# A change to a kernel

A Trainium2 kernel in Tile for eight cores. Each change is traced through the code before it is run; then its result is given, and at the end why.

## The inputs

From the reference program:

~~~python
kernel_name = 'mk_sandwich_d1_jaxref_r8_5f4898'
~~~

The reference program's inputs, by name, type and shape, before any split over the cores:

~~~text
L0_attn_hidden_states: bfloat16 [8, 256, 256]
L0_attn_in_proj_w: bfloat16 [10304, 256]
L0_attn_conv_w: bfloat16 [6144, 4]
L0_attn_conv_b: bfloat16 [6144]
L0_attn_dt_bias: bfloat16 [64]
L0_attn_A_log: bfloat16 [64]
L0_attn_D: bfloat16 [64]
L0_attn_norm_w: bfloat16 [4096]
L0_attn_out_proj_w: bfloat16 [256, 4096]
L0_ffn_gate_w: bfloat16 [8, 256]
L0_ffn_expert_fc1: bfloat16 [8, 176, 256]
L0_ffn_expert_fc2: bfloat16 [8, 176, 256]
L0_ffn_expert_proj: bfloat16 [8, 256, 176]
L0_ffn_shared_fc1: bfloat16 [704, 256]
L0_ffn_shared_fc2: bfloat16 [704, 256]
L0_ffn_shared_proj: bfloat16 [256, 704]
L0_ffn_shared_gate_w: bfloat16 [1, 256]
~~~

## The kernel

This version passes the check below.

~~~python
import concourse.bass as bass
import concourse.tile as tile
from concourse import mybir
from concourse.masks import make_identity
from concourse.kernels.custom_comms.mesh import (
    tile_mesh_allgather_device,
    tile_mesh_alltoall_device,
)
ACT = mybir.ActivationFunctionType
ALU = mybir.AluOpType
BF = mybir.dt.bfloat16
F32 = mybir.dt.float32
ALL = ("core_a", "core_b", "hbm")
GROUPS = [list(range(8))]
EPS = 1e-5
NB, L, HID = 8, 256, 256
H_LOC, P_HD = 8, 64
CH = H_LOC * P_HD
NPH = 4
BPP = NB // NPH
F_E, F_S = 176, 88
NCH = 17
def input_shard_spec():
    return {
        "L0_attn_dt_bias": (ALL,),
        "L0_attn_A_log": (ALL,),
        "L0_attn_D": (ALL,),
        "L0_attn_norm_w": (ALL,),
        "L0_attn_out_proj_w": (None, ALL),
        "L0_ffn_expert_fc1": (ALL, None, None),
        "L0_ffn_expert_fc2": (ALL, None, None),
        "L0_ffn_expert_proj": (None, ALL, None),
        "L0_ffn_shared_fc1": (ALL, None),
        "L0_ffn_shared_fc2": (ALL, None),
        "L0_ffn_shared_proj": (ALL, None),
    }
def flo(a):
    return min(a * 128, 2112 - 128)
def bc(ap, axis, n):
    a = ap.unsqueeze(axis)
    shape = list(a.shape)
    shape[axis] = n
    return a.to_broadcast(shape)
class Kernel:
    def __init__(self, tc, ins, outs):
        self.tc, self.nc = tc, tc.nc
        self.i = {k.replace("L0_attn_", "").replace("L0_ffn_", ""): v for k, v in ins.items()}
        self.out = outs[0]
    def loads(self):
        nc, i, c = self.nc, self.i, self.cp
        pid = nc.partition_id()
        x = i["hidden_states"]
        self.xin = [c.tile([128, 4, HID], BF, name=f"xin{p}") for p in range(NPH)]
        def load_x(p, eng):
            eng.dma_start(
                out=self.xin[p][:],
                in_=x[BPP * p : BPP * (p + 1)].rearrange("b (j p) c -> p (b j) c", p=128),
            )
        w, cw, cb = i["in_proj_w"], i["conv_w"], i["conv_b"]
        self.wnat = c.tile([128, 10, HID], BF, name="wnat")
        self.wdt_nat = c.tile([8, HID], BF, name="wdt_nat")
        self.cw = c.tile([128, 6, 4], BF, name="cw")
        self.small = c.tile([128, 3, 8], BF, name="small_in")
        load_x(0, nc.sync)
        load_x(1, nc.sync)
        nc.scalar.dma_start(
            out=self.wnat[:, 8:10, :],
            in_=w[8192:10240, :].rearrange("(n r) c -> r n c", n=2)[bass.ds(pid * 128, 128)],
        )
        nc.sync.dma_start(
            out=self.wnat[:, 0:4, :],
            in_=w[bass.ds(4096 + pid * 512, 512), :].rearrange("(a p) c -> p a c", p=128),
        )
        nc.scalar.dma_start(
            out=self.cw[:, 4:6, :],
            in_=cw[4096:6144, :].rearrange("(n r) k -> r n k", n=2)[bass.ds(pid * 128, 128)],
        )
        nc.scalar.dma_start(
            out=self.cw[:, 0:4, :],
            in_=cw[bass.ds(pid * 512, 512), :].rearrange("(a p) k -> p a k", p=128),
        )
        nc.sync.dma_start(out=self.wdt_nat[:], in_=w[bass.ds(10240 + pid * 8, 8), :])
        for n, key in enumerate(("dt_bias", "A_log", "D")):
            nc.scalar.dma_start(out=self.small[:, n, :], in_=i[key][:].partition_broadcast(128))
        nc.sync.dma_start(out=self.brow[0:1, 0:CH], in_=cb[bass.ds(pid * 512, 512)].unsqueeze(0))
        nc.sync.dma_start(
            out=self.brow[0:1, CH : CH + 256].rearrange("o (n r) -> o n r", n=2),
            in_=cb[4096:6144].rearrange("(n r) -> n r", n=2)[:, bass.ds(pid * 128, 128)].unsqueeze(0),
        )
        nc.sync.dma_start(
            out=self.wnat[:, 4:8, :],
            in_=w[bass.ds(pid * 512, 512), :].rearrange("(a p) c -> p a c", p=128),
        )
        for p in range(2, NPH):
            load_x(p, nc.sync)
        self.wo_nat = c.tile([128, 2, CH], BF, name="wo_nat")
        nc.sync.dma_start(
            out=self.wo_nat[:], in_=i["out_proj_w"].rearrange("(a p) c -> p a c", p=128)
        )
        self.nw_in = c.tile([128, 4], BF, name="nw_in")
        nc.sync.dma_start(out=self.nw_in[:], in_=i["norm_w"][:].rearrange("(a p) -> p a", p=128))
        self.fcn = self.work.tile([88, 2, 3, HID], BF, name="rx", bufs=3)
        for w_, (e, s) in enumerate((("expert_fc1", "shared_fc1"), ("expert_fc2", "shared_fc2"))):
            nc.sync.dma_start(
                out=self.fcn[:, w_, 0:2, :], in_=i[e][0].rearrange("(a p) c -> p a c", p=88)
            )
            nc.sync.dma_start(out=self.fcn[:, w_, 2, :], in_=i[s][:, :])
        self.prn = self.work.tile([32, 2112], BF, name="f_hh", bufs=2)
        nc.sync.dma_start(
            out=self.prn[:, 0:1408].rearrange("p (e f) -> p e f", e=8),
            in_=i["expert_proj"].rearrange("e c f -> c e f"),
        )
        nc.sync.dma_start(out=self.prn[:, 1408:2112], in_=i["shared_proj"][:, :])
        self.gnat = c.tile([9, HID], BF, name="gnat")
        nc.sync.dma_start(out=self.gnat[0:8, :], in_=i["gate_w"][:, :])
        nc.sync.dma_start(out=self.gnat[8:9, :], in_=i["shared_gate_w"][:, :])
        self.xres = c.tile([64, NPH, HID], BF, name="xres")
        xr = x.rearrange("(p n) l c -> n l p c", n=2)
        for n in range(2):
            nc.sync.dma_start(
                out=self.xres[32 * n : 32 * n + 32], in_=xr[n][bass.ds(pid * 32, 32)],
            )
    def consts(self):
        nc, c = self.nc, self.cp
        self.mhalf = c.tile([128, 4], F32, name="mhalf")
        nc.vector.memset(self.mhalf[:], -0.5)
        self.ident = c.tile([128, 128], BF, name="ident")
        make_identity(nc, self.ident[:])
        self.RL = c.tile([128, 8, 3, 4, 32], BF, name="RL")
        nc.gpsimd.memset(self.RL[:], 0.0)
        nc.gpsimd.memset(self.RL[:, :, 0, :, 6:9], 1.0)
        nc.gpsimd.memset(self.RL[:, :, 1, :, 0:3], 1.0)
        nc.gpsimd.memset(self.RL[:, :, 2, :, 3:6], 1.0)
        self.hnT = c.tile([128, 2, NB, L], BF, name="hnT")
        self.brow = c.tile([128, CH + 256], BF, name="brow")
        nc.vector.memset(self.brow[:], 0.0)
        self.orow = c.tile([128, 512], BF, name="orow")
        nc.vector.memset(self.orow[:], 0.0)
        nc.vector.memset(self.orow[0:1, :], 1.0)
        self.xraw = c.tile([128, 4, BPP, 3 + L], BF, name="xraw")
        nc.vector.memset(self.xraw[:, :, :, 0:3], 0.0)
        self.bcraw = c.tile([128, 2, BPP, 3 + L], BF, name="bcraw")
        nc.vector.memset(self.bcraw[:, :, :, 0:3], 0.0)
        lnw = c.tile([128, 1], F32, name="lnw")
        nc.scalar.activation(out=lnw[:], in_=self.mhalf[:, 0:1], func=ACT.Exp)
    def consts2(self):
        nc, c = self.nc, self.cp
        self.tri = c.tile([128, 128], F32, name="tri")
        nc.gpsimd.memset(self.tri[:], 1.0)
        nc.gpsimd.affine_select(
            out=self.tri[:], in_=self.tri[:], compare_op=ALU.is_ge, fill=0.0,
            base=0, pattern=[[1, 128]], channel_multiplier=-1,
        )
        self.ones32 = c.tile([128, 128], F32, name="ones32")
        nc.gpsimd.memset(self.ones32[:], 1.0)
        self.negr = c.tile([128, 4, 128], BF, name="negr")
        nc.gpsimd.memset(self.negr[0:32], 0.0)
        nc.gpsimd.affine_select(
            out=self.negr[0:32], in_=self.negr[0:32], compare_op=ALU.is_ge, fill=-1e30,
            base=0, pattern=[[32, 4], [-1, 128]], channel_multiplier=1,
        )
        for q in range(1, 4):
            nc.vector.tensor_copy(out=self.negr[32 * q : 32 * q + 32], in_=self.negr[0:32])
        self.onesb = c.tile([128, 32], BF, name="onesb")
        nc.gpsimd.memset(self.onesb[:], 1.0)
        self.meancol = c.tile([128, 1], BF, name="meancol")
        nc.gpsimd.memset(self.meancol[:], 1.0 / (32 * 4096))
    def consts3(self):
        nc, c = self.nc, self.cp
        self.sel = c.tile([9, 2112], BF, name="sel")
        nc.gpsimd.memset(self.sel[:], 1.0)
        e = self.sel[:, 0:1408]
        nc.gpsimd.affine_select(
            out=e, in_=e, compare_op=ALU.is_ge, fill=0.0, base=0,
            pattern=[[1, 1408]], channel_multiplier=-F_E,
        )
        nc.gpsimd.affine_select(
            out=e, in_=e, compare_op=ALU.is_gt, fill=0.0, base=F_E,
            pattern=[[-1, 1408]], channel_multiplier=F_E,
        )
        s = self.sel[:, 1408:2112]
        nc.gpsimd.affine_select(
            out=s, in_=s, compare_op=ALU.is_ge, fill=0.0, base=-8,
            pattern=[[0, 704]], channel_multiplier=1,
        )
    def small_consts(self):
        nc, c = self.nc, self.cp
        self.negA = c.tile([128, 8], F32, name="negA")
        ea = c.tile([128, 8], F32, name="ea")
        nc.scalar.activation(out=ea[:], in_=self.small[:, 1, :], func=ACT.Exp)
        nc.vector.tensor_scalar_mul(out=self.negA[:], in0=ea[:], scalar1=-1.0)
        self.dtb = c.tile([128, 8], F32, name="dtb")
        nc.vector.tensor_copy(out=self.dtb[:], in_=self.small[:, 0, :])
    def small_consts2(self):
        nc, c = self.nc, self.cp
        dh = c.tile([128, 8], F32, name="dh")
        nc.vector.tensor_scalar_mul(out=dh[:], in0=self.small[:, 2, :], scalar1=0.5)
        self.DI = c.tile([128, 8, 128], BF, name="DI")
        nc.gpsimd.tensor_tensor(
            out=self.DI[:], in0=bc(self.ident[:], 1, 8), in1=bc(dh[:], 2, 128), op=ALU.mult
        )
        self.nw = c.tile([128, 4], F32, name="nw")
        nc.vector.tensor_scalar_mul(out=self.nw[:], in0=self.nw_in[:], scalar1=0.5)
    def wtrans(self, name, src, n, tag, eng):
        nc = self.nc
        t = self.cp.tile([128, 2, n * 128], BF, name=name)
        ps = self.ps.tile([128, 2, n * 128], BF, name="g", bufs=4)
        for k in range(2):
            for a in range(n):
                nc.tensor.transpose(
                    out=ps[:, k, a * 128 : (a + 1) * 128],
                    in_=self.wnat[:, src + a, k * 128 : (k + 1) * 128], identity=self.ident[:],
                )
        eng(out=t[:], in_=ps[:])
        return t
    def conv_taps(self):
        nc, c = self.nc, self.cp
        self.dg = c.tile([128, 6, 4, 128], BF, name="dg")
        for a in (4, 5, 0, 1, 2, 3):
            (nc.gpsimd if a < 4 else nc.vector).tensor_tensor(
                out=self.dg[:, a], in0=bc(self.ident[:], 1, 4), in1=bc(self.cw[:, a, :], 2, 128), op=ALU.mult
            )
    def dt_weights(self):
        nc, c = self.nc, self.cp
        self.wdt = c.tile([128, 2, 8], BF, name="wdt")
        ps = self.ps.tile([128, 2, 8], BF, name="g", bufs=4)
        for k in range(2):
            nc.tensor.transpose(
                out=ps[:, k, :], in_=self.wdt_nat[:, k * 128 : (k + 1) * 128], identity=self.ident[0:8, 0:8]
            )
        nc.vector.tensor_copy(out=self.wdt[:], in_=ps[:])
    def out_weights(self):
        nc, c = self.nc, self.cp
        self.wo = c.tile([128, 4, HID], BF, name="wo")
        ps = self.ps.tile([128, 4, HID], BF, name="g", bufs=4)
        for ct in range(4):
            for a in range(2):
                nc.tensor.transpose(
                    out=ps[:, ct, a * 128 : (a + 1) * 128],
                    in_=self.wo_nat[:, a, ct * 128 : (ct + 1) * 128], identity=self.ident[:],
                )
        for ct in range(4):
            nc.vector.tensor_scalar(
                out=self.wo[:, ct, :], in0=ps[:, ct, :], scalar1=self.nw[:, ct : ct + 1], scalar2=None,
                op0=ALU.mult,
            )
    def ffn_weights(self):
        tc, nc, c = self.tc, self.nc, self.cp
        mE = c.tile([128, 4, F_E], BF, name="mE")
        mS = c.tile([128, 4, F_S], BF, name="mS")
        for w in range(2):
            ps = self.ps.tile([128, 2, 3, 88], BF, name="g", bufs=4)
            for k in range(2):
                for a in range(3):
                    nc.tensor.transpose(
                        out=ps[:, k, a, :], in_=self.fcn[:, w, a, k * 128 : (k + 1) * 128],
                        identity=self.ident[0:88, 0:88],
                    )
            nc.vector.tensor_copy(
                out=mE[:, 2 * w : 2 * w + 2, :], in_=ps[:, :, 0:2, :].rearrange("p k a f -> p k (a f)")
            )
            nc.scalar.copy(out=mS[:, 2 * w : 2 * w + 2, :], in_=ps[:, :, 2, :])
        mP = c.tile([128, NCH, 32], BF, name="mP")
        ps = self.ps.tile([128, NCH, 32], BF, name="g", bufs=4)
        for a in range(NCH):
            nc.tensor.transpose(
                out=ps[:, a, :], in_=self.prn[:, flo(a) : flo(a) + 128], identity=self.ident[0:32, 0:32]
            )
        nc.vector.memset(mP[0:64, NCH - 1, :], 0.0)
        nc.scalar.copy(out=mP[:, 0 : NCH - 1, :], in_=ps[:, 0 : NCH - 1, :])
        nc.vector.tensor_copy(out=mP[64:128, NCH - 1, :], in_=ps[64:128, NCH - 1, :])
        self.gT = c.tile([128, 2, 9], BF, name="gT")
        ps = self.ps.tile([128, 2, 10], BF, name="g", bufs=4)
        for k in range(2):
            nc.tensor.transpose(
                out=ps[:, k, 0:9], in_=self.gnat[:, k * 128 : (k + 1) * 128], identity=self.ident[0:9, 0:9]
            )
        nc.vector.tensor_copy(out=self.gT[:], in_=ps[:, :, 0:9])
        self.fE = c.tile([128, 4, 8, F_E], BF, name="fE")
        self.fS = c.tile([128, 4, 8, F_S], BF, name="fS")
        self.pr = c.tile([128, 8, NCH * 32], BF, name="pr")
        with tc.collective(
            replica_groups=GROUPS, shared_outs=[self.fE[:], self.fS[:], self.pr[:]], sems=1
        ) as cc:
            (recv,) = cc.sems
            n = 0
            for dst, src, pat in (
                (self.fE, mE[:], "R p w f -> S p w R f"),
                (self.fS, mS[:], "R p w f -> S p w R f"),
                (self.pr, mP[:].rearrange("p a c -> p (a c)"), "R p f -> S p R f"),
            ):
                cc.remote_dma_broadcast_einops(dst[:], src, remote_sem=recv, repeat=pat)
                n += 16
            cc.wait_inc(recv, n, acquire=[self.fE[:], self.fS[:], self.pr[:]])
    def rstd(self, out, var):
        nc = self.nc
        n = out.shape[1]
        t = self.work.tile([out.shape[0], n], F32, name=f"rstd{n}", bufs=4)
        nc.vector.tensor_scalar_add(out=t[:], in0=var, scalar1=EPS)
        nc.gpsimd.tensor_tensor(out=out, in0=t[:], in1=self.mhalf[0 : out.shape[0], 0:n], op=ALU.pow)
    def ln_in(self, p):
        nc, w = self.nc, self.work
        st = w.tile([128, 4, 6], F32, name="st", bufs=2)
        mv = w.tile([128, 4, 2], F32, name="mv", bufs=2)
        rs = w.tile([128, 4], F32, name="rs", bufs=2)
        hn = w.tile([128, 4, HID], BF, name="hn", bufs=2)
        xin = self.xin[p]
        for t in range(4):
            nc.vector.bn_stats(out=st[:, t, :], in_=xin[:, t, :])
        for t in range(4):
            nc.vector.bn_aggr(out=mv[:, t, :], in_=st[:, t, :])
        self.rstd(rs[:], mv[:, :, 1])
        yield
        for t in range(4):
            nc.vector.tensor_scalar(
                out=hn[:, t, :], in0=xin[:, t, :], scalar1=mv[:, t, 0:1], scalar2=rs[:, t : t + 1],
                op0=ALU.subtract, op1=ALU.mult,
            )
        yield
        ps = self.ps.tile([128, 2, 4, 128], BF, name="g", bufs=4)
        for k in range(2):
            for t in range(4):
                nc.tensor.transpose(
                    out=ps[:, k, t, :], in_=hn[:, t, k * 128 : (k + 1) * 128], identity=self.ident[:]
                )
        nc.vector.tensor_copy(
            out=self.hnT[:, :, BPP * p : BPP * (p + 1), :],
            in_=ps[:].rearrange("p k (b j) i -> p k b (j i)", b=BPP),
        )
        yield
    def silu2(self, out, ps):
        nc = self.nc
        th = self.work.tile(list(ps.shape), F32, name="th", bufs=3)
        nc.scalar.activation(out=th[:], in_=ps, func=ACT.Tanh, scale=0.5)
        nc.vector.scalar_tensor_tensor(out=out, in0=th[:], scalar=1.0, in1=ps, op0=ALU.add, op1=ALU.mult)
    def gtile(self, p, shape, early=False):
        if early and p == 0:
            return self.ps.tile(shape, F32, name="d", bufs=4)
        return self.ps.tile(shape, F32, name="g", bufs=4)
    def project(self, p, w, lo, early=False):
        ps = self.gtile(p, [128, BPP, L], early)
        for k in range(2):
            self.nc.tensor.matmul(
                out=ps[:], lhsT=w[:, k, lo : lo + 128], rhs=self.hnT[:, k, BPP * p : BPP * (p + 1), :],
                start=(k == 0), stop=(k == 1),
            )
        return ps
    def stage_bc(self, p):
        nc, w = self.nc, self.work
        bcT = self.P[p]["bcT"] = w.tile([128, 2, BPP, L], BF, name="bcT", bufs=2)
        raw = self.bcraw
        for n in range(2):
            ps = self.project(p, self.wbc, n * 128, True)
            nc.scalar.copy(out=raw[:, n, :, 3 : 3 + L], in_=ps[:])
            yield
        for n in range(2):
            ps = self.gtile(p, [128, BPP, L])
            nc.tensor.matmul(
                out=ps[:].rearrange("p b i -> p (b i)"), lhsT=self.brow[:, CH + n * 128 : CH + (n + 1) * 128],
                rhs=self.orow[:], start=True, stop=False,
            )
            for tap in range(4):
                nc.tensor.matmul(
                    out=ps[:], lhsT=self.dg[:, 4 + n, tap], rhs=raw[:, n, :, tap : tap + L], start=False, stop=(tap == 3)
                )
            self.silu2(bcT[:, n], ps[:])
            yield
    def stage_x(self, p):
        nc, w = self.nc, self.work
        xs = self.P[p]["xs"] = w.tile([128, 2, BPP, CH], BF, name="xs", bufs=2)
        raw = self.xraw
        for ct in range(4):
            ps = self.project(p, self.wx, ct * 128, True)
            (nc.vector.tensor_copy if ct % 2 else nc.scalar.copy)(out=raw[:, ct, :, 3 : 3 + L], in_=ps[:])
            yield
        for b in range(BPP):
            for jt in range(2):
                ps = self.gtile(p, [128, 4, 128])
                nc.tensor.matmul(
                    out=ps[:].rearrange("p a c -> p (a c)"), lhsT=self.orow[:, 0:128], rhs=self.brow[:, 0:CH], start=True, stop=False
                )
                for ct in range(4):
                    for tap in range(4):
                        nc.tensor.matmul(
                            out=ps[:, ct], lhsT=raw[:, ct, b, jt * 128 + tap : jt * 128 + tap + 128],
                            rhs=self.dg[:, ct, tap], start=False, stop=(ct == 3 and tap == 3),
                        )
                self.silu2(xs[:, jt, b, :], ps[:].rearrange("p a c -> p (a c)"))
                yield
    def stage_z(self, p):
        sz = self.P[p]["sz"] = self.work.tile([128, 4, BPP, L], BF, name="sz", bufs=2)
        for ct in range(4):
            ps = self.project(p, self.wz, ct * 128)
            self.silu2(sz[:, ct], ps[:])
            yield
    def dt_pair(self, u):
        nc, c, w = self.nc, self.cp, self.work
        nt = 4 * BPP
        ps = self.ps.tile([128, nt, 8], F32, name="g", bufs=4)
        for n in range(2):
            for jt in range(2):
                for b in range(BPP):
                    t = (n * 2 + jt) * BPP + b
                    for k in range(2):
                        nc.tensor.matmul(
                            out=ps[:, t, :],
                            lhsT=self.hnT[:, k, BPP * (2 * u + n) + b, jt * 128 : jt * 128 + 128],
                            rhs=self.wdt[:, k, :], start=(k == 0), stop=(k == 1),
                        )
        sh = [128, nt, 8]
        v = w.tile(sh, F32, name="dt_v", bufs=1)
        nc.vector.tensor_tensor(out=v[:], in0=ps[:], in1=bc(self.dtb[:], 1, nt), op=ALU.add)
        na = w.tile(sh, F32, name="dt_na", bufs=1)
        nc.vector.scalar_tensor_tensor(out=na[:], in0=v[:], scalar=-1.0, in1=v[:], op0=ALU.mult, op1=ALU.min)
        e = w.tile(sh, F32, name="dt_e", bufs=1)
        nc.scalar.activation(out=e[:], in_=na[:], func=ACT.Exp)
        l = w.tile(sh, F32, name="dt_l", bufs=1)
        nc.scalar.activation(out=l[:], in_=e[:], func=ACT.Ln, bias=1.0)
        dt = w.tile(sh, F32, name="dt", bufs=1)
        nc.vector.scalar_tensor_tensor(out=dt[:], in0=v[:], scalar=0.0, in1=l[:], op0=ALU.max, op1=ALU.add)
        dA = self.dA[u] = c.tile(sh, F32, name=f"dA{u}")
        nc.vector.tensor_tensor(out=dA[:], in0=dt[:], in1=bc(self.negA[:], 1, nt), op=ALU.mult)
        dth = self.dth[u] = c.tile(sh, F32, name=f"dth{u}")
        nc.vector.tensor_scalar_mul(out=dth[:], in0=dt[:], scalar1=0.5)
    def decay(self, p):
        nc, w, P = self.nc, self.work, self.P[p]
        RL = self.RL
        if p % 2 == 0:
            dA5 = self.dA[p // 2][:].rearrange("p (u j b) h -> p u j b h", u=2, j=2)
            cs = self.ps.tile([128, 2, 2, BPP, 8], F32, name="g", bufs=4)
            nc.tensor.matmul(out=cs[:, :, 0], lhsT=self.tri[:], rhs=dA5[:, :, 0], start=True, stop=True)
            nc.tensor.matmul(out=cs[:, :, 1], lhsT=self.tri[:], rhs=dA5[:, :, 1], start=True, stop=False)
            nc.tensor.matmul(out=cs[:, :, 1], lhsT=self.ones32[:], rhs=dA5[:, :, 0], start=False, stop=True)
            Rv = RL[:, :, 0, :, 0:6].rearrange("p t q (s n) -> p t q s n", s=2)
            def part(n):
                return Rv[:, :, :, :, n]
            csv = cs[:].rearrange("p u j b (q s) -> p (u j b) q s", s=2)
            r1 = w.tile([128, 8, 4, 2], F32, name="r1", bufs=1)
            r2 = w.tile([128, 8, 4, 2], F32, name="r2", bufs=1)
            nc.vector.tensor_copy(out=part(0), in_=csv)
            nc.vector.tensor_tensor(out=r1[:], in0=csv, in1=part(0), op=ALU.subtract)
            nc.vector.tensor_copy(out=part(1), in_=r1[:])
            nc.vector.tensor_tensor(out=r2[:], in0=r1[:], in1=part(1), op=ALU.subtract)
            nc.vector.tensor_copy(out=part(2), in_=r2[:])
            for s in range(2):
                nc.vector.tensor_scalar_mul(
                    out=RL[:, :, 1 + s, :, 6:9], in0=RL[:, :, 0, :, 3 * s : 3 * s + 3], scalar1=-1.0
                )
        yield
        RLT = P["RLT"] = w.tile([128, BPP, 3, 2, 128], BF, name="RLT", bufs=2)
        for b in range(BPP):
            pt = self.ps.tile([128, 3, 2, 128], BF, name="g", bufs=4)
            for kind in range(3):
                for jt in range(2):
                    nc.tensor.transpose(
                        out=pt[:, kind, jt, :],
                        in_=RL[:, (p % 2) * 4 + jt * BPP + b, kind].rearrange("p q c -> p (q c)"), identity=self.ident[:],
                    )
            nc.vector.tensor_copy(out=RLT[:, b], in_=pt[:])
            yield
    def mix(self, p):
        nc, w, P = self.nc, self.work, self.P[p]
        bcT = P["bcT"]
        CB = P["CB"] = w.tile([128, BPP, 3, 128], BF, name="cb", bufs=2)
        for b in range(BPP):
            ps = self.ps.tile([128, 3, 128], F32, name="g", bufs=4)
            nc.tensor.matmul(
                out=ps[:, 0:2, :], lhsT=bcT[:, 0, b, 0:128], rhs=bcT[:, 1, b, :], start=True, stop=True
            )
            nc.tensor.matmul(
                out=ps[:, 2, :], lhsT=bcT[:, 0, b, 128:256], rhs=bcT[:, 1, b, 128:256], start=True, stop=True
            )
            nc.scalar.mul(out=CB[:, b], in_=ps[:], mul=0.25)
            yield
        xdt = P["xdt"] = w.tile([128, 2, BPP, CH], BF, name="xdt", bufs=2)
        for b in range(BPP):
            for jt in range(2):
                nc.gpsimd.tensor_tensor(
                    out=xdt[:, jt, b, :].rearrange("p (h e) -> p h e", h=8),
                    in0=P["xs"][:, jt, b, :].rearrange("p (h e) -> p h e", h=8),
                    in1=bc(self.dth[p // 2][:, ((p % 2) * 2 + jt) * BPP + b, :], 2, P_HD), op=ALU.mult,
                )
            yield
    def stage_b(self, p):
        nc, w, P = self.nc, self.work, self.P[p]
        RLT, CB = P["RLT"], P["CB"]
        M1, M0 = [], {}
        d = [self.ps.tile([128, BPP, 2, 128], F32, name="d", bufs=4) for _ in range(4)]
        for b in range(BPP):
            for s in range(2):
                for q in range(4):
                    r = slice(32 * q, 32 * q + 9)
                    nc.tensor.matmul(
                        out=d[q][:, b, s, :], lhsT=RLT[r, b, 1 + s, 1, :], rhs=RLT[r, b, 0, 1, :],
                        start=(b == 0 and s == 0), stop=False,
                    )
        for i in range(4):
            for q in range(4):
                r = slice(32 * q, 32 * q + 32)
                nc.tensor.matmul(
                    out=d[q][:].rearrange("p b s i -> p (b s) i")[:, :, 32 * i : 32 * i + 32],
                    lhsT=self.negr[r, i, :], rhs=bc(self.ident[r, r], 1, 4), start=False, stop=(i == 3),
                )
        for q in range(4):
            e = w.tile([128, BPP, 2, 128], BF, name="E", bufs=4)
            nc.scalar.activation(out=e[:], in_=d[q][:], func=ACT.Exp)
            m = w.tile([128, BPP, 2, 128], BF, name="M1", bufs=4)
            nc.vector.tensor_tensor(out=m[:], in0=e[:], in1=bc(CB[:, :, 2, :], 2, 2), op=ALU.mult)
            M1.append(m)
        yield
        y2 = w.tile([128, 4, BPP, L], BF, name="y2", bufs=1)
        yg = w.tile([128, 4, BPP, L], BF, name="yg", bufs=1)
        def decays(b):
            M0[b] = []
            d = [self.ps.tile([128, 2, L], F32, name="d", bufs=4) for _ in range(4)]
            for s in range(2):
                for q in range(4):
                    r = slice(32 * q, 32 * q + 9)
                    nc.tensor.matmul(
                        out=d[q][:, s, :], lhsT=RLT[r, b, 1 + s, 0, :],
                        rhs=RLT[r, b, 0].rearrange("p j i -> p (j i)"), start=(s == 0), stop=False,
                    )
            for i in range(4):
                for q in range(4):
                    r = slice(32 * q, 32 * q + 32)
                    nc.tensor.matmul(
                        out=d[q][:, :, 32 * i : 32 * i + 32],
                        lhsT=self.negr[r, i, :], rhs=bc(self.ident[r, r], 1, 2), start=False, stop=(i == 3),
                    )
            for q in range(4):
                e = w.tile([128, 2, L], BF, name="E", bufs=4)
                nc.scalar.activation(out=e[:], in_=d[q][:], func=ACT.Exp)
                m = w.tile([128, 2, L], BF, name="M0", bufs=8)
                nc.vector.tensor_tensor(
                    out=m[:], in0=e[:], in1=bc(CB[:, b, 0:2, :].rearrange("p j i -> p (j i)"), 1, 2), op=ALU.mult
                )
                M0[b].append(m)
        def outputs(b, cp):
            xs, xdt, sz = P["xs"], P["xdt"], P["sz"]
            yp = self.ps.tile([128, 2, L], F32, name="g", bufs=4)
            for cc in range(2):
                ct = 2 * cp + cc
                for n in range(4):
                    for s in range(2):
                        h = 2 * ct + s
                        hc = slice(h * P_HD, (h + 1) * P_HD)
                        o = yp[64 * s : 64 * s + 64, cc, :]
                        if n == 0:
                            nc.tensor.matmul(out=o, lhsT=xdt[:, 0, b, hc], rhs=M0[b][ct][:, s, :], start=True, stop=False)
                        elif n == 1:
                            nc.tensor.matmul(out=o[:, 128:256], lhsT=xdt[:, 1, b, hc], rhs=M1[ct][:, b, s, :], start=False, stop=False)
                        else:
                            jt = n - 2
                            nc.tensor.matmul(
                                out=o[:, jt * 128 : jt * 128 + 128], lhsT=xs[:, jt, b, hc], rhs=self.DI[:, h, :],
                                start=False, stop=(jt == 1),
                            )
            nc.scalar.activation(out=y2[:, 2 * cp : 2 * cp + 2, b, :], in_=yp[:], func=ACT.Square)
            nc.vector.tensor_tensor(
                out=yg[:, 2 * cp : 2 * cp + 2, b, :], in0=yp[:], in1=sz[:, 2 * cp : 2 * cp + 2, b, :], op=ALU.mult
            )
        for b in range(BPP):
            decays(b)
            yield
        for b in range(BPP):
            for cp in range(2):
                outputs(b, cp)
                yield
        pay = w.tile([128, 8, 3, BPP, 32], BF, name="pay", bufs=1)
        for c in range(3):
            ps = self.ps.tile([128, BPP, L], F32, name="g", bufs=4)
            for ct in range(4):
                if c < 2:
                    nc.tensor.matmul(
                        out=ps[:], lhsT=self.wo[:, ct, c * 128 : (c + 1) * 128], rhs=yg[:, ct], start=(ct == 0), stop=(ct == 3)
                    )
                else:
                    nc.tensor.matmul(
                        out=ps[32 * ct : 32 * ct + 32], lhsT=self.onesb[:], rhs=y2[:, ct], start=True, stop=True
                    )
            dst = pay[:, :, c].rearrange("p r b t -> p b r t")
            src = ps[:].rearrange("p b (r t) -> p b r t", t=32)
            if c == 0 and p + 1 < NPH:
                nc.vector.tensor_copy(out=dst, in_=src)
            else:
                nc.scalar.copy(out=dst, in_=src)
            yield
        rx = P["rx"] = self.work.tile([128, 8, 3 * BPP * 32], BF, name="rx", bufs=3)
        tile_mesh_alltoall_device(
            self.tc, rx[:], pay[:].rearrange("p r c b t -> p r (c b t)"), replica_groups=GROUPS
        )
    def ffn(self, phases):
        nc, w = self.nc, self.work
        T = 64 * len(phases)
        ps = self.ps.tile([T, HID + 1], F32, name="g", bufs=4)
        for n, p in enumerate(phases):
            v = self.P[p]["rx"][:].rearrange("p s (c t) -> p s c t", c=3)
            tp = slice(64 * n, 64 * n + 64)
            for c in range(3):
                for s in range(8):
                    o = ps[tp, c * 128 : (c + 1) * 128] if c < 2 else ps[tp, 256:257]
                    nc.tensor.matmul(
                        out=o, lhsT=v[:, s, c, :], rhs=self.ident[:] if c < 2 else self.meancol[:],
                        start=(s == 0), stop=(s == 7),
                    )
            if n + 1 < len(phases):
                yield
        st = w.tile([T, 6], F32, name="f_st", bufs=2)
        mv = w.tile([T, 2], F32, name="f_mv", bufs=2)
        ve = w.tile([T, 1], F32, name="f_ve", bufs=2)
        nc.vector.bn_stats(out=st[:], in_=ps[:, 0:HID])
        nc.vector.tensor_scalar(
            out=ve[:], in0=ps[:, 256:257], scalar1=EPS, scalar2=EPS, op0=ALU.add, op1=ALU.mult
        )
        nc.vector.bn_aggr(out=mv[:], in_=st[:])
        ra = w.tile([T, 1], F32, name="f_ra", bufs=2)
        nc.vector.tensor_tensor(out=ve[:], in0=ve[:], in1=mv[:, 1:2], op=ALU.add)
        nc.gpsimd.tensor_tensor(out=ra[:], in0=ve[:], in1=self.mhalf[0:T, 0:1], op=ALU.pow)
        x1 = w.tile([T, HID], F32, name="x1", bufs=2)
        for n, p in enumerate(phases):
            tp = slice(64 * n, 64 * n + 64)
            nc.vector.scalar_tensor_tensor(
                out=x1[tp], in0=ps[tp, 0:HID], scalar=ra[tp], in1=self.xres[:, p], op0=ALU.mult, op1=ALU.add
            )
        st2 = w.tile([T, 6], F32, name="f_st", bufs=2)
        mv2 = w.tile([T, 2], F32, name="f_mv", bufs=2)
        nc.vector.bn_stats(out=st2[:], in_=x1[:])
        nc.vector.bn_aggr(out=mv2[:], in_=st2[:])
        r2 = w.tile([T, 1], F32, name="f_r2", bufs=2)
        self.rstd(r2[:], mv2[:, 1:2])
        xc = w.tile([T, HID], F32, name="f_y", bufs=1)
        nc.vector.tensor_scalar(out=xc[:], in0=x1[:], scalar1=mv2[:, 0:1], scalar2=None, op0=ALU.subtract)
        hn = w.tile([T, HID], BF, name="f_hn", bufs=2)
        nc.vector.tensor_scalar(out=hn[:], in0=xc[:], scalar1=r2[:], scalar2=None, op0=ALU.mult)
        mr = w.tile([T, 1], F32, name="f_mr", bufs=2)
        nc.vector.tensor_tensor(out=mr[:], in0=mv[:, 0:1], in1=ra[:], op=ALU.mult)
        nc.vector.tensor_scalar(out=x1[:], in0=x1[:], scalar1=mr[:], scalar2=None, op0=ALU.subtract)
        yield
        pt = self.ps.tile([128, 2, T], BF, name="g", bufs=4)
        for k in range(2):
            nc.tensor.transpose(out=pt[:, k, :], in_=hn[:, k * 128 : (k + 1) * 128], identity=self.ident[0:T, 0:T])
        hT = w.tile([128, 2, T], BF, name="f_hT", bufs=2)
        nc.vector.tensor_copy(out=hT[:], in_=pt[:])
        yield
        pl = self.ps.tile([T, 9], F32, name="g", bufs=4)
        for k in range(2):
            nc.tensor.matmul(out=pl[:], lhsT=hT[:, k, :], rhs=self.gT[:, k, :], start=(k == 0), stop=(k == 1))
        lg = w.tile([T, 9], F32, name="f_lg", bufs=2)
        nc.vector.tensor_copy(out=lg[:], in_=pl[:])
        top = w.tile([T, 8], F32, name="f_top", bufs=2)
        nc.vector.max(out=top[:], in_=lg[:, 0:8])
        nmx = w.tile([T, 1], F32, name="f_nmx", bufs=2)
        nc.vector.tensor_scalar_mul(out=nmx[:], in0=top[:, 0:1], scalar1=-1.0)
        pe = w.tile([T, 9], F32, name="f_pe", bufs=2)
        sm = w.tile([T, 1], F32, name="f_sm", bufs=2)
        nc.scalar.activation(out=pe[:, 0:8], in_=lg[:, 0:8], func=ACT.Exp, bias=nmx[:], accum_out=sm[:])
        nc.scalar.activation(out=pe[:, 8:9], in_=lg[:, 8:9], func=ACT.Exp, scale=-1.0)
        rc = w.tile([T, 2], F32, name="f_rc", bufs=2)
        nc.vector.tensor_copy(out=rc[:, 0:1], in_=sm[:])
        nc.vector.tensor_scalar_add(out=rc[:, 1:2], in0=pe[:, 8:9], scalar1=1.0)
        nc.vector.reciprocal(out=rc[:], in_=rc[:])
        cm = w.tile([T, 9], BF, name="f_cm", bufs=2)
        keep = w.tile([T, 8], F32, name="f_keep", bufs=2)
        nc.vector.tensor_scalar(
            out=keep[:], in0=lg[:, 0:8], scalar1=top[:, 1:2], scalar2=rc[:, 0:1], op0=ALU.is_ge, op1=ALU.mult
        )
        nc.vector.tensor_tensor(out=cm[:, 0:8], in0=keep[:], in1=pe[:, 0:8], op=ALU.mult)
        nc.vector.tensor_copy(out=cm[:, 8:9], in_=rc[:, 1:2])
        yield
        if phases[0] == 0:
            hh = self.cp.tile([128, NCH, T], BF, name="wnat")
        else:
            hh = w.tile([128, NCH, T], BF, name="f_hh", bufs=2)
        cT = w.tile([9, T], BF, name="f_cT", bufs=2)
        G = 512 // T
        sizes = (4, 4, 3, 3, 3) if T == 128 else (6, 6, 5)
        groups = [(sum(sizes[:m]), n) for m, n in enumerate(sizes)]
        def fcw(wk, a):
            f0 = flo(a)
            if f0 < 1408:
                return self.fE[:, wk].rearrange("p r f -> p (r f)")[:, f0 : f0 + 128]
            return self.fS[:, wk].rearrange("p r f -> p (r f)")[:, f0 - 1408 : f0 - 1408 + 128]
        for m, (g0, ng) in enumerate(groups):
            pn = "g" if phases[0] == 0 and m < 2 else "d"
            p1 = self.ps.tile([128, G, T], F32, name=pn, bufs=4)
            p2 = self.ps.tile([128, G, T], F32, name=pn, bufs=4)
            for which, pp in ((0, p1), (1, p2)):
                for a in range(ng):
                    for k in range(2):
                        nc.tensor.matmul(
                            out=pp[:, a, :], lhsT=fcw(2 * which + k, g0 + a), rhs=hT[:, k, :],
                            start=(k == 0), stop=(k == 1),
                        )
            th = w.tile([128, G, T], F32, name="th", bufs=3)
            u = w.tile([128, G, T], BF, name="f_u", bufs=3)
            nc.scalar.activation(out=th[:, 0:ng], in_=p1[:, 0:ng], func=ACT.Tanh, scale=0.5)
            nc.vector.scalar_tensor_tensor(
                out=u[:, 0:ng], in0=th[:, 0:ng], scalar=1.0, in1=p1[:, 0:ng], op0=ALU.add, op1=ALU.mult
            )
            src = p2
            if m % 2:
                src = w.tile([128, G, T], BF, name="f_u", bufs=3)
                nc.scalar.copy(out=src[:, 0:ng], in_=p2[:, 0:ng])
            nc.vector.tensor_tensor(out=hh[:, g0 : g0 + ng], in0=src[:, 0:ng], in1=u[:, 0:ng], op=ALU.mult)
            yield
            if m == (1 if phases[0] == 0 else len(groups) - 1):
                pc = self.ps.tile([9, T], BF, name="g", bufs=4)
                nc.tensor.transpose(out=pc[:], in_=cm[:], identity=self.ident[0:T, 0:T])
                nc.vector.tensor_copy(out=cT[:], in_=pc[:])
        for g0, ng in groups:
            p3 = self.ps.tile([128, G, T], F32, name="g", bufs=4)
            for a in range(ng):
                nc.tensor.matmul(
                    out=p3[:, a, :], lhsT=self.sel[:, flo(g0 + a) : flo(g0 + a) + 128], rhs=cT[:],
                    start=True, stop=True,
                )
            cb = w.tile([128, G, T], BF, name="f_u", bufs=3)
            nc.scalar.mul(out=cb[:, 0:ng], in_=p3[:, 0:ng], mul=0.5)
            v = hh[:, g0 : g0 + ng]
            nc.vector.tensor_tensor(out=v, in0=v, in1=cb[:, 0:ng], op=ALU.mult)
            yield
        po = self.ps.tile([T, HID], F32, name="g", bufs=4)
        prv = self.pr[:].rearrange("p r (a c) -> p r a c", a=NCH)
        for a in range(NCH):
            nc.tensor.matmul(
                out=po[:].rearrange("p (r c) -> p r c", r=8), lhsT=hh[:, a, :], rhs=prv[:, :, a, :],
                start=(a == 0), stop=(a == NCH - 1),
            )
        st3 = w.tile([T, 6], F32, name="f_st", bufs=2)
        mv3 = w.tile([T, 2], F32, name="f_mv", bufs=2)
        nc.vector.bn_stats(out=st3[:], in_=po[:])
        nc.vector.bn_aggr(out=mv3[:], in_=st3[:])
        r3 = w.tile([T, 1], F32, name="f_r3", bufs=2)
        self.rstd(r3[:], mv3[:, 1:2])
        y = w.tile([T, HID], F32, name="f_y", bufs=1)
        nc.vector.tensor_scalar(out=y[:], in0=po[:], scalar1=mv3[:, 0:1], scalar2=None, op0=ALU.subtract)
        yo = w.tile([T, HID], BF, name="f_yo", bufs=2)
        nc.vector.scalar_tensor_tensor(
            out=yo[:], in0=y[:], scalar=r3[:], in1=x1[:], op0=ALU.mult, op1=ALU.add
        )
        ev = self.work.tile([T, 8, HID], BF, name="every", bufs=2)
        tile_mesh_allgather_device(self.tc, ev[:], yo[:], "R p f -> S p R f", replica_groups=GROUPS)
        for k in range(2 * len(phases)):
            (nc.scalar if k % 2 and phases[0] == NPH - 1 else nc.sync).dma_start(
                out=self.out[2 * phases[0] + k].rearrange("(r t) c -> t r c", t=32),
                in_=ev[k * 32 : (k + 1) * 32],
            )
    def run(self):
        tc = self.tc
        with tc.tile_pool(name="const", bufs=1) as self.cp, tc.tile_pool(name="work", bufs=2) as self.work, \
                tc.tile_pool(name="ps", bufs=1, space=bass.MemoryType.PSUM) as self.ps, \
                tc.manual_schedule(engines={mybir.EngineType.PE, mybir.EngineType.Pool}):
            self.P = [{} for _ in range(NPH)]
            nc = self.nc
            self.dA, self.dth = {}, {}
            none = iter(())
            et = mybir.EngineType
            PRE = {et.DVE, et.SP, et.Activation}
            with tc.manual_schedule(engines=PRE):
                self.consts()
                self.loads()
                L0, L1 = self.ln_in(0), self.ln_in(1)
                self.wbc = self.wtrans("wbc", 8, 2, "g", nc.scalar.copy)
                next(L0)
                next(L1)
                self.dt_weights()
                self.wx = self.wtrans("wx", 0, 4, "g", nc.scalar.copy)
                next(L0)
                next(L0)
                next(L1)
                next(L1)
                self.conv_taps()
                bc0, x0, z0 = self.stage_bc(0), self.stage_x(0), self.stage_z(0)
                next(bc0)
                next(bc0)
                self.small_consts()
                self.dt_pair(0)
                for _ in range(4):
                    next(x0)
                self.consts2()
                d0, m0 = self.decay(0), self.mix(0)
                next(bc0)
                next(d0)
                next(bc0)
                self.small_consts2()
                next(x0)
                next(d0)
                next(d0)
                next(m0)
                next(m0)
                self.wz = self.wtrans("wz", 4, 4, "g", nc.scalar.copy)
                next(x0)
                next(m0)
            self.out_weights()
            for p in range(NPH):
                B = self.stage_b(p)
                C = X = Z = D = M = F = G = S = T = none
                if p + 1 < NPH:
                    C, X, Z = self.stage_bc(p + 1), self.stage_x(p + 1), self.stage_z(p + 1)
                    D, M = self.decay(p + 1), self.mix(p + 1)
                plan = "B C C X X B X X C C B D X Z B X Z B D X Z B D X Z B M M B B B M M"
                if p == 0:
                    S, T = self.ln_in(2), self.ln_in(3)
                    plan = (
                        "B x x C C B z z S T B m z z B X X B X X S T B C C B S T X Z D X Z D D B X Z B X Z M M B M M"
                    )
                if p == 1:
                    self.consts3()
                    plan = "B W C C X X B X X C C B t B B B B X Z D X Z D X Z D X Z M M B B B M M"
                if p == 2:
                    fa, fb, fc = self.ffn((0, 1)), self.ffn((2,)), self.ffn((3,))
                    F = fa
                    plan = "B C C X X B X X C C B F D X Z B F X Z B D X Z B F D X Z B M M B F B B M M"
                if p == 3:
                    F, G = fa, fb
                    plan = "B F B F B F G B F B F B G F B F B G F B F F B F B"
                gens = {"B": B, "C": C, "X": X, "Z": Z, "D": D, "M": M, "F": F, "G": G, "S": S, "T": T}
                gens.update({"x": x0, "z": z0, "m": m0})
                for step in plan.split():
                    if step == "W":
                        self.ffn_weights()
                    elif step == "t":
                        self.dt_pair(1)
                    else:
                        next(gens[step], None)
                for n in "CXZDMBST":
                    for _ in gens[n]:
                        pass
            for step in "G G G G G G H G H H H H H H H H H H".split():
                next({"G": G, "H": fc}[step], None)
            for g in (F, G, fc):
                for _ in g:
                    pass
def kernel(tc: tile.TileContext, ins: dict, outs: list) -> None:
    Kernel(tc, ins, outs).run()
~~~

## The check

Each version is built for the chip and then run in the instruction-level simulator with its race detector on. The run must end, and the outputs must be finite and agree with the reference within bounds. A version can fail by a data race, a semaphore race, a deadlock, NaN or inf, wrong values, a read of memory that it has not written, or a refusal by the build. The simulator fills memory that was never written with NaN and refuses most reads of bytes that still belong to an earlier tile. Tile gives a tile its slot at its first write; tiles of one tag take their slots in the order in which the code first writes them, while other ready work may be reordered; a deadlock over slots is found when the kernel is built. The race detector takes semaphore waits and drains, with what follows from them, as order. Queue order serves between TensorE's matmuls and transposes, except in the row-tile case below; on another engine it does not order a compute instruction's write after an earlier compute instruction's read, whatever the distance. It also counts as data races, when nothing orders them, two engines on one PSUM bank and 32-partition quadrant, reads included; two matmuls from different row tiles of one tiling mode into one bank and quadrant; and two Pool instructions in which different Q7 cores both read or both write the same 16 partitions, the cores being counted from each operand's start partition. A wait on an engine's compute instruction covers its earlier compute instructions. Most reads of SBUF or PSUM bytes last written under another tensor's name are refused, padding included.

## Change 1, to the kernel above

~~~diff
--- before.py
+++ after.py
@@ -580,7 +580,7 @@
                     )
             dst = pay[:, :, c].rearrange("p r b t -> p b r t")
             src = ps[:].rearrange("p b (r t) -> p b r t", t=32)
-            if c == 0 and p + 1 < NPH:
+            if c == (0 if p + 1 < NPH else 1):
                 nc.vector.tensor_copy(out=dst, in_=src)
             else:
                 nc.scalar.copy(out=dst, in_=src)
@@ -616,7 +616,10 @@
         ra = w.tile([T, 1], F32, name="f_ra", bufs=2)
         nc.vector.tensor_tensor(out=ve[:], in0=ve[:], in1=mv[:, 1:2], op=ALU.add)
         nc.gpsimd.tensor_tensor(out=ra[:], in0=ve[:], in1=self.mhalf[0:T, 0:1], op=ALU.pow)
-        x1 = w.tile([T, HID], F32, name="x1", bufs=2)
+        if phases[0] == NPH - 1:
+            x1 = self.cp.tile([T, HID], F32, name="xin0")
+        else:
+            x1 = w.tile([T, HID], F32, name="x1", bufs=2)
         for n, p in enumerate(phases):
             tp = slice(64 * n, 64 * n + 64)
             nc.vector.scalar_tensor_tensor(
@@ -813,7 +816,7 @@
                     plan = "B C C X X B X X C C B F D X Z B F X Z B D X Z B F D X Z B M M B F B B M M"
                 if p == 3:
                     F, G = fa, fb
-                    plan = "B F B F B F G B F B F B G F B F B G F B F F B F B"
+                    plan = "B F B F B F G B F B F B G B G B B B"
                 gens = {"B": B, "C": C, "X": X, "Z": Z, "D": D, "M": M, "F": F, "G": G, "S": S, "T": T}
                 gens.update({"x": x0, "z": z0, "m": m0})
                 for step in plan.split():
@@ -826,8 +829,8 @@
                 for n in "CXZDMBST":
                     for _ in gens[n]:
                         pass
-            for step in "G G G G G G H G H H H H H H H H H H".split():
-                next({"G": G, "H": fc}[step], None)
+            for step in "F F F F F G H F G G H G G G H H H H H G H H H H H H H H".split():
+                next({"F": F, "G": G, "H": fc}[step], None)
             for g in (F, G, fc):
                 for _ in g:
                     pass
~~~

### Trace

1. The diff, hunk by hunk.
 - Hunk 1, `if c == (0 if p + 1 < NPH else 1):`, alters the engine for one `pay` copy, only at p = 3. It touches PSUM tag `g` and tile `pay`.
 - Hunk 2 moves `x1` of the `(3,)` pass from work tag `x1` (bufs=2) to const tag `xin0` (bufs=1), shape [64, 256] F32.
 - Hunk 3 shortens the p = 3 plan: fewer F steps and one fewer B.
 - Hunk 4 gives a new tail over F, G and H, which interleaves three `ffn` generators. It touches every `f_*` tag, `every`, `th`, PSUM `g`/`d`, and the order of collectives.

2. Hunk 1. For p = 0..2 the expression is 0, as before: c=0 goes to DVE, c=1 and c=2 to ACT. At p = 3 it is 1: c=0 on ACT, c=1 on DVE, c=2 on ACT. Each c is copied exactly once, so `pay` is fully written before the all-to-all. The source is fp32 PSUM and the destination bf16 SBUF; the Trainium skill's PSUM page lets both VectorE and ScalarE read PSUM. Each c has its own `g` tile, hence its own bank, and one reading engine. No collision arises.

3. Hunk 2, space and bytes. `xin0` was [128, 4, 256] bf16, 2048 bytes per partition. The new tile needs 256 × 4 = 1024 bytes, so the slot does not grow. Is the old tile still needed? Its readers are `bn_stats` and `tensor_scalar` in `ln_in(0)`, both exhausted in the prelude by L0's three `next` calls. The new tile gets the slot at its first write, after the old tile's release, which depends on all its accessors. The name is taken once more only, since only `fc` has `phases[0] == 3`.

4. Hunk 2, initialisation. For phases (3,) the loop has n=0, `tp` = 0..64, and `out=x1[tp]` covers all 64 rows and 256 columns. `bn_stats(in_=x1[:])` reads only those. The final `in1=x1[:]` reads the same tile after the in-place subtract of `mr`. Every read follows a write under the new name. The writing operands are PSUM `ps`, scalar `ra` and `self.xres[:, p]`, all starting at partition 0, so the two-SBUF-input quadrant warning does not apply.

5. Hunk 3, generator counts. `fa` has T=128: yields are 1 (first phase), 2 (`mr`), 3 (`hT`), 4 (`cm`), five groups to 9, five `p3` steps to 14; call 15 finishes. At p = 2 the plan has four F, so `fa` stops after `cm`. The new p = 3 plan has five F: calls 5 to 9, all groups done. G runs three times: `fb` reaches its `cm` (yields 1, 2, 3).

6. Does B still finish? `stage_b` yields 1 + 2 + 4 + 3 = 10 times, and call 11 issues the all-to-all. The new plan holds ten B. The loop `for n in "CXZDMBST"` drains B, so `tile_mesh_alltoall_device` for p = 3 is issued before the tail. F and G are not among those letters, so they remain suspended as the tail expects.

7. Hunk 4, the tail by hand. F×5 are calls 10 to 14. G is call 4 of `fb`. H is call 1 of `fc`, which reads `P[3]["rx"]`, set in step 6. F is call 15 of `fa`: `po` and all-gather. G G are calls 5, 6; H is 2; G G G are 7, 8, 9; H×5 are 3 to 7; G is call 10, the `fb` all-gather. Eight H remain: 8, 9, 10 finish `fc`, and the rest return `None` by the default. Nothing is skipped.

8. Can the three live passes need more slots than a tag has? `x1`: `fa` holds one to call 15, `fb` another to call 10; `fc`, starting at H1 before call 15, would be third, but it now uses `xin0`. So two slots suffice.

9. `f_hT`: `fa`'s ends with call 9, `fb`'s with call 6, before H2 writes a third. `f_cm`: `fa`'s is transposed in call 7; `fb`'s is written at call 3 and transposed in call 7; `fc`'s at H3 takes the slot `fa` left. `f_cT`: `fa`'s ends at call 14; `fb`'s is written at G7, `fc`'s at H7, so two live. `f_hh`: `prn` ended in `ffn_weights`, then `fb` and `fc` take two slots; `fa` uses `wnat` in the const pool. All fit.

10. Short-lived tags: `f_y` (bufs=1) holds `xc` until `hn` in one call, or `y` until `yo` in one call. In code order `fc`'s `xc` comes before `fa`'s `y`, so `fa`'s end waits on the p = 3 all-to-all. Does that all-to-all wait on `fa`? It needs `pay` and an `rx` slot; `rx` order is `fcn`, rx0, rx1, rx2, rx3, and the fourth reuse needs rx0's readers, run at p = 2. No cycle. `f_st`, `f_mv`, `f_ra`, `f_ve`, `f_u` and `th` likewise begin and end within one call.

11. PSUM: `fb` and `fc` have one phase, so `if n + 1 < len(phases): yield` never suspends with `ps` held. Every `g` or `d` tile in the tail is written and read within its call, at most two `d` or a couple of `g` at once out of four. PE order from the plan is therefore a feasible serial order. In `stage_b` the row tiles still write separate `d[q]` banks.

12. Collectives now run all-to-all 3, gather `fa`, gather `fb`, gather `fc`, identically on every core. `every` has two slots; the third gather reuses `fa`'s after its output DMAs, as the wait on release gives. The helper bodies are left out; nothing printed ties their semaphores to the previous order. Pool `pow` operands all start at partition 0, so core assignment stays aligned.

13. Weighing: counts, slots and bytes all close. The riskiest new access is `fc`'s `x1` in `xin0` while `fa` and `fb` hold both `x1` slots; it is closed by `x1 = self.cp.tile([T, HID], F32, name="xin0")`, whose earlier tile was last read in `ln_in(0)`. The remaining doubt is the unprinted collective helpers. The forecast is a pass.

Verdict before the run: it passes the check (chance of passing: 88 in 100).

### Result

The version passed the check.

## Why change 1 passed

A near version deadlocked:

~~~text
concourse.bass_interp.DeadlockException: Deadlock detected!
Tile x1_2639 (needed by I-2640, InstTensorScalarPtr from kernel.py::622) is waiting for a slot of tag 'x1' (without tag= or offset=, a tile's tag is its name) of pool 'work' (bufs=2); all of that tag's slots are held by x1_1861, x1_2349.
If the tiles on a line above must be live at the same time, raise bufs= for their tag or give some of them another tag.
Core 0, ins I-2643, InstBNStats from kernel.py::627 deadlocked waiting for instruction I-2640, InstTensorScalarPtr from kernel.py::622 to complete in instruction I-2643
[cut]
~~~

From that version to this one:

~~~diff
--- before.py
+++ after.py
@@ -617,5 +617,8 @@
         nc.vector.tensor_tensor(out=ve[:], in0=ve[:], in1=mv[:, 1:2], op=ALU.add)
         nc.gpsimd.tensor_tensor(out=ra[:], in0=ve[:], in1=self.mhalf[0:T, 0:1], op=ALU.pow)
-        x1 = w.tile([T, HID], F32, name="x1", bufs=2)
+        if phases[0] == NPH - 1:
+            x1 = self.cp.tile([T, HID], F32, name="xin0")
+        else:
+            x1 = w.tile([T, HID], F32, name="x1", bufs=2)
         for n, p in enumerate(phases):
             tp = slice(64 * n, 64 * n + 64)
~~~

The change lets `fc` start while `fa` is unfinished. In the new tail the first H follows F calls 10 to 14 and `fb`'s call 4, so `fa` still needs its `x1` for `in1=x1[:]` in call 15 and `fb` needs its own until call 10. Tag `x1` has `bufs=2`, so a third tile would have no slot.

`x1 = self.cp.tile([T, HID], F32, name="xin0")` gives `fc` its own place: 1024 bytes in a 2048-byte slot whose old tile was last read in `ln_in(0)`.

The near version lacks only that branch. Its message shows `x1_2639` waiting, with both slots held by `x1_1861` and `x1_2349` (likely `fa`'s and `fb`'s), and I-2643 `InstBNStats` waiting for I-2640. The cycle likely closes on Pool, which `tc.manual_schedule` keeps in program order: `fc`'s `rstd` pow for `r2` precedes `fa`'s pow for `r3`, and `fa`'s `yo` needs `r3` before its `x1` is released. Tag `f_y` (bufs=1) ties `xc` before `y` the same way.

The deciding rule, slots held until the last accessor, comes from the message and the code. In the first kernel `fa` ended in the p = 3 plan, before `fc` wrote its `x1`; only `fb`, with its call 10 left, still held one, so two slots sufficed.

The trace in hindsight. Step 8 decided it: two `x1` slots suffice only because `fc` uses `xin0`; the near message confirms it.

Step 9 is false in "so two live": `fa`'s `cT` ends at call 14, `fb`'s lives from G7 to G9, and `fc`'s starts at H7, so one is live at a time. Step 10 is false in "the fourth reuse": with three `rx` slots, `rx3` is the fifth tile and the second reuse; the dependence on `rx0`'s readers stands. Neither changes the finding.

Step 12 rested on left-out collective helpers; the pass settles this gather order for the check, not for a chip (not run).

To carry over. When a change interleaves passes that share tags, list for each tag the tiles live at every new start, up to their last accessor, and compare with `bufs`, following the fixed program order of manually scheduled engines.
